# A change to a kernel

A Trainium2 kernel in Tile for eight cores. Each change is traced through the code before it is run; then its result is given, and at the end why.

## The inputs

From the reference program:

~~~python
kernel_name = 'mk_seq_preln_d1_jaxref_r4_24ad5a'
_drawn_inputs = setup_float32
def setup_float32(seed: int=0):
    np.random.seed(seed)
    _w = jnp.asarray
    def _L0_attn_setup():
        import jax, jax.numpy as jnp
        import numpy as np
        import math
        DIM = 256
        NUM_HEADS = 16
        HEAD_DIM = DIM // NUM_HEADS
        MAX_BIAS = 8.0
        SCALE = HEAD_DIM ** (-0.5)
        def _alibi_slopes(n):
            def pow2(n):
                start = 2.0 ** (-2.0 ** (-(math.log2(n) - 3)))
                return [start * start ** i for i in range(n)]
            if math.log2(n).is_integer():
                return pow2(n)
            c = 2 ** math.floor(math.log2(n))
            return pow2(c) + _alibi_slopes(2 * c)[0::2][:n - c]
        def _rotate_half(t):
            t1, t2 = jnp.split(t, 2, axis=-1)
            return jnp.concatenate([-t2, t1], axis=-1)
        key = jax.random.key(0)
        k1, k2, k3, k4 = jax.random.split(key, 4)
        B, N, C = (2, 512, DIM)
        x = jax.random.normal(k1, (B, N, C), dtype=jnp.float32)
        qkv_w = jax.random.normal(k2, (3 * C, C), dtype=jnp.float32) * C ** (-0.5)
        proj_w = jax.random.normal(k3, (C, C), dtype=jnp.float32) * C ** (-0.5)
        proj_b = jax.random.normal(k4, (C,), dtype=jnp.float32) * 0.01
        slopes = jnp.asarray(np.array(_alibi_slopes(NUM_HEADS), dtype=np.float32))
        return {'x': x, 'qkv_w': qkv_w, 'proj_w': proj_w, 'proj_b': proj_b, 'slopes': slopes}
    _L0_attn_in = _L0_attn_setup()
    def _L0_ffn_setup():
        import jax, jax.numpy as jnp
        import numpy as np
        key = jax.random.key(0)
        k1, k2, k3, k4, k5 = jax.random.split(key, 5)
        d_in, d_out, r = (256, 256, 32)
        x = jax.random.normal(k1, (8, 2048, d_in), dtype=jnp.float32)
        W = jax.random.normal(k2, (d_out, d_in), dtype=jnp.float32) * (1.0 / np.sqrt(d_in))
        b = jax.random.normal(k3, (d_out,), dtype=jnp.float32) * 0.01
        V_r = jax.random.normal(k4, (d_in, r), dtype=jnp.float32) * (1.0 / np.sqrt(d_in))
        C = jax.random.normal(k5, (d_out, r), dtype=jnp.float32) * (1.0 / np.sqrt(r))
        return {'x': x, 'W': W, 'b': b, 'V_r': V_r, 'C': C}
    _L0_ffn_in = _L0_ffn_setup()
    _d = {'L0_attn_x': _L0_attn_in['x'], 'L0_attn_qkv_w': _L0_attn_in['qkv_w'], 'L0_attn_proj_w': _L0_attn_in['proj_w'], 'L0_attn_proj_b': _L0_attn_in['proj_b'], 'L0_attn_slopes': _L0_attn_in['slopes'], 'L0_ffn_W': _L0_ffn_in['W'], 'L0_ffn_b': _L0_ffn_in['b'], 'L0_ffn_V_r': _L0_ffn_in['V_r'], 'L0_ffn_C': _L0_ffn_in['C']}
    _x0 = _d['L0_attn_x']
    _d['L0_attn_x'] = jax.random.normal(jax.random.fold_in(jax.random.key(0), 1), (32, 512, 256), dtype=_x0.dtype)
    del _x0
    return _d
def setup_float32(seed=0):
    import zlib
    import numpy as np
    out = dict(_drawn_inputs(seed))
    spreads = {}
    factors = {'L0_attn_proj_b': 6.307, 'L0_ffn_b': 8.0}
    for name, (base, spread) in spreads.items():
        noise = np.random.default_rng([zlib.crc32(name.encode()), seed]).standard_normal(out[name].shape)
        drawn = base * np.exp(spread * noise) if base else spread * noise
        out[name] = jnp.asarray(drawn.astype(out[name].dtype))
    for name, factor in factors.items():
        out[name] = (out[name] * factor).astype(out[name].dtype)
    return out
def setup_inputs():
    return {k: jnp.asarray(v).astype(jnp.bfloat16) for k, v in setup_float32(0).items()}
~~~

## The kernel

This version passes the check below.

~~~python
import numpy as np
import ml_dtypes
from contextlib import ExitStack
import concourse.bass as bass
import concourse.tile as tile
from concourse import mybir
F32 = mybir.dt.float32
BF16 = mybir.dt.bfloat16
ALU = mybir.AluOpType
ACTF = mybir.ActivationFunctionType
ET = mybir.EngineType
NB = 4
H = 16
D = 16
C = 256
S = 512
NBLK = 4
G = 4
P = 128
RING = 48
EPS = 1e-5
NU = NB * G * 16
STEPS = []
while sum(STEPS) < NU:
    STEPS.append(min(3 - len(STEPS) % 2, NU - sum(STEPS)))
NT = len(STEPS)
SHIFT = 6.0
DIAG = 66.0
RC_MIN = 1e-35
RC_MAX = 1e4
G_MAX = 19.0
N_OK = NB * G * NBLK * 4 + G
FORCE_SLOW = False
PARTS = [(0, 2), (2, 1), (3, 1)]
def input_shard_spec():
    return {"L0_attn_x": (("core_a", "core_b", "hbm"), None, None)}
def _trig_table():
    inv_freq = 1.0 / 10000.0 ** (np.arange(0, D, 2, dtype=np.float32) / D)
    freqs = np.arange(S, dtype=np.float32)[:, None] * inv_freq[None, :].astype(np.float32)
    cos = np.tile(np.cos(freqs), (1, 2))
    sin = np.sin(freqs)
    trig = np.concatenate([cos, -sin, sin], axis=1).astype(np.float32)
    trig = trig.reshape(NBLK, P, 32).transpose(1, 0, 2).reshape(P, -1)
    k = np.arange(P, dtype=np.float32)
    m = np.minimum(k[:, None] - k[None, :], 0.0)
    return np.ascontiguousarray(np.concatenate([trig, m], axis=1).astype(np.float32))
def _feature_table():
    tok = np.arange(S)
    qb = tok // P
    rel = (tok % P).astype(np.float32)
    f = np.zeros((S, 2, 32), np.float32)
    for kb in range(3):
        after = (qb > kb).astype(np.float32)
        here = (qb == kb).astype(np.float32)
        f[:, 0, 16 + kb] = -after
        f[:, 1, 16 + kb] = here * (P - rel)
        f[:, 0, 19 + kb] = -after * rel
        f[:, 1, 19 + kb] = here
        f[:, 0, 22 + kb] = -after * P * (qb - kb - 1)
        f[:, 1, 22 + kb] = here
    for kb in range(4):
        here = (qb == kb).astype(np.float32)
        f[:, 0, 25 + kb] = here
        f[:, 1, 25 + kb] = -4.0 * DIAG * here
    f[:, 0, 29] = 1.0
    f[:, 1, 29] = -4.0 * SHIFT
    t = np.broadcast_to(f.reshape(NBLK, P, 2, 1, 32), (NBLK, P, 2, 4, 32))
    t = t.transpose(1, 0, 2, 3, 4).reshape(P, -1)
    return np.ascontiguousarray(t).astype(ml_dtypes.bfloat16)
def kernel(tc: tile.TileContext, ins: dict, outs: list) -> None:
    nc = tc.nc
    with ExitStack() as es:
        _build(tc, nc, ins, outs[0], es)
def _build(tc, nc, ins, out_d, es):
    x_d = ins["L0_attn_x"]
    groups = [list(range(8))]
    cpool = es.enter_context(tc.tile_pool(name="const", bufs=1))
    xpool = es.enter_context(tc.tile_pool(name="xp", bufs=3))
    wpool = es.enter_context(tc.tile_pool(name="work", bufs=2))
    spool = es.enter_context(tc.tile_pool(name="spsum", bufs=1, space=bass.MemoryType.PSUM))
    mpool = es.enter_context(tc.tile_pool(name="mpsum", bufs=3, space=bass.MemoryType.PSUM))
    ident_d = nc.inline_tensor(np.eye(P, dtype=np.float32).astype(ml_dtypes.bfloat16), name="ident_c")
    mask_d = nc.inline_tensor(np.kron(np.eye(8), np.ones((16, 16))).astype(ml_dtypes.bfloat16), name="mask_c")
    trig_d = nc.inline_tensor(_trig_table(), name="trig_c")
    feat_d = nc.inline_tensor(_feature_table(), name="feat_c")
    x_t = {}
    def load_x(b):
        x_t[b] = xpool.tile([P, NBLK, C], BF16, name="x_t")
        nc.sync.dma_start(out=x_t[b][:], in_=x_d[b].rearrange("(k p) c -> p k c", p=P))
    load_x(0)
    ident = cpool.tile([P, P], BF16, name="ident")
    nc.scalar.dma_start(out=ident[:], in_=ident_d[:])
    wq_nat = cpool.tile([P, 6, C], BF16, name="wq_nat")
    wq_v = ins["L0_attn_qkv_w"].rearrange("(j p) c -> p j c", p=P)
    nc.scalar.dma_start(out=wq_nat[:], in_=wq_v)
    trig = cpool.tile([P, NBLK * 32 + P], F32, name="trig")
    nc.sync.dma_start(out=trig[:], in_=trig_d[:])
    sl = cpool.tile([P, H], BF16, name="sl")
    nc.sync.dma_start(out=sl[:], in_=ins["L0_attn_slopes"][:].partition_broadcast(P))
    qk_tok = []
    for g in range(G):
        t = cpool.tile([P, NBLK, 2, 4, 32], BF16, name=f"qk_tok{g}")
        nc.sync.dma_start(out=t[:].rearrange("p a b c d -> p (a b c d)"), in_=feat_d[:])
        qk_tok.append(t)
    pw_nat = cpool.tile([P, 2, C], BF16, name="pw_nat")
    nc.sync.dma_start(out=pw_nat[:], in_=ins["L0_attn_proj_w"].rearrange("(j p) c -> p j c", p=P))
    fw_nat = cpool.tile([P, 2, C], BF16, name="fw_nat")
    nc.sync.dma_start(out=fw_nat[:], in_=ins["L0_ffn_W"].rearrange("(j p) c -> p j c", p=P))
    vc_nat = cpool.tile([P, 2, 2, 32], BF16, name="vc_nat")
    nc.sync.dma_start(out=vc_nat[:, 0], in_=ins["L0_ffn_V_r"].rearrange("(j p) r -> p j r", p=P))
    nc.sync.dma_start(out=vc_nat[:, 1], in_=ins["L0_ffn_C"].rearrange("(j p) r -> p j r", p=P))
    hmask = cpool.tile([P, P], BF16, name="hmask")
    nc.sync.dma_start(out=hmask[:], in_=mask_d[:])
    brow = cpool.tile([P, 2, 2, C], BF16, name="brow")
    one0 = cpool.tile([P, P], BF16, name="one0")
    ones = cpool.tile([P, 1], BF16, name="ones")
    nc.gpsimd.memset(ones[:], 1.0)
    neghalf = cpool.tile([P, NBLK], F32, name="neghalf")
    nc.gpsimd.memset(neghalf[:], -0.5)
    v_aug = [cpool.tile([P, NBLK, H, 32], BF16, name=f"v_aug{i}") for i in range(2)]
    p_ring = cpool.tile([P, RING, S], BF16, name="p_ring")
    e_t = cpool.tile([P, H, P], BF16, name="e_t")
    a_t = cpool.tile([P, H], F32, name="a_t")
    a4 = cpool.tile([P, H], BF16, name="a4")
    wT = cpool.tile([P, 2, 3 * C], BF16, name="wT")
    pT = cpool.tile([P, 2, C], BF16, name="pT")
    fT = cpool.tile([P, 2, C], BF16, name="fT")
    warm = cpool.tile([P, 1], F32, name="warm")
    diag_c = cpool.tile([P, 1], F32, name="diag_c")
    nc.gpsimd.memset(diag_c[:], DIAG)
    rc_all = cpool.tile([P, NB, G, NBLK, 4], F32, name="rc_all")
    cnt = cpool.tile([P, 3], F32, name="cnt")
    tv = trig[:, 0 : NBLK * 32].rearrange("p (k t) -> p k t", k=NBLK)
    mtab = trig[:, NBLK * 32 : NBLK * 32 + P]
    def bank_bf(w=1024):
        return mpool.tile([P, w], BF16, name="ps_bf", tag="m")
    def bank_f():
        return mpool.tile([P, 512], F32, name="ps_f", tag="m")
    lnt = {}
    def ln_st(key, src, k):
        if key not in lnt:
            n = src.shape[1]
            st = wpool.tile([P, n, 6], F32, name=f"st{n}")
            mv = wpool.tile([P, n, 2], F32, name=f"mv{n}")
            ve = wpool.tile([P, n], F32, name=f"ve{n}")
            rs = wpool.tile([P, n], F32, name=f"rs{n}")
            lnt[key] = (st, mv, ve, rs)
        nc.vector.bn_stats(out=lnt[key][0][:, k, :], in_=src[:, k, :])
    def ln_ag(key):
        st, mv, ve, rs = lnt[key]
        n = st.shape[1]
        for k in range(n):
            nc.vector.bn_aggr(out=mv[:, k, :], in_=st[:, k, :])
        nc.vector.tensor_scalar(out=ve[:], in0=mv[:, :, 1], scalar1=EPS, scalar2=None, op0=ALU.add)
    def ln_pow(key):
        st, mv, ve, rs = lnt[key]
        nc.gpsimd.tensor_tensor(out=rs[:], in0=ve[:], in1=neghalf[:, 0 : st.shape[1]], op=ALU.pow)
    def ln_nm(key, src, dst, k):
        st, mv, ve, rs = lnt[key]
        nc.vector.tensor_scalar(out=dst[:, k, :], in0=src[:, k, :], scalar1=mv[:, k, 0:1],
                                scalar2=rs[:, k : k + 1], op0=ALU.subtract, op1=ALU.mult)
    def ln_all(key, src, dst):
        n = src.shape[1]
        for k in range(n):
            ln_st(key, src, k)
        ln_ag(key)
        ln_pow(key)
        for k in range(n):
            ln_nm(key, src, dst, k)
    def transpose_tok(src, dst):
        n = src.shape[1]
        ps = bank_bf()
        for k in range(n):
            for cc in range(2):
                o = (cc * n + k) * P
                nc.tensor.transpose(ps[:, o : o + P], src[:, k, cc * P : (cc + 1) * P], ident[:])
        nc.vector.tensor_copy(dst[:], ps[:, 0 : 2 * n * P].rearrange("p (a b) -> p a b", a=2))
    xn_t, xT, qkT, o_tok = {}, {}, {}, {}
    def A1_norm(b, k):
        if k == 0:
            xn_t[b] = wpool.tile([P, NBLK, C], BF16, name="xn")
        ln_nm(("x", b), x_t[b], xn_t[b], k)
    def A2(b):
        xT[b] = wpool.tile([P, 2, S], BF16, name="xT")
        transpose_tok(xn_t.pop(b), xT[b])
    def A3(b, g):
        ps = bank_f()
        for k in range(NBLK):
            for cc in range(2):
                nc.tensor.matmul(ps[:, k * P : (k + 1) * P], lhsT=xT[b][:, cc, k * P : (k + 1) * P],
                                 rhs=wT[:, cc, g * P : (g + 1) * P], start=cc == 0, stop=cc == 1)
        pv = ps[:].rearrange("p (k h d) -> p k h d", k=NBLK, d=D)
        t1 = wpool.tile([P, NBLK, 8, D], BF16, name="t1")
        t2 = wpool.tile([P, NBLK, 8, D], BF16, name="t2")
        nc.vector.tensor_tensor(out=t1[:], in0=pv, in1=tv[:, :, 0:16].unsqueeze(2).to_broadcast([P, NBLK, 8, D]),
                                op=ALU.mult)
        nc.vector.tensor_tensor(out=t2[:, :, :, 0:8], in0=pv[:, :, :, 8:16],
                                in1=tv[:, :, 16:24].unsqueeze(2).to_broadcast([P, NBLK, 8, 8]), op=ALU.mult)
        nc.vector.tensor_tensor(out=t2[:, :, :, 8:16], in0=pv[:, :, :, 0:8],
                                in1=tv[:, :, 24:32].unsqueeze(2).to_broadcast([P, NBLK, 8, 8]), op=ALU.mult)
        nc.vector.tensor_tensor(out=qk_tok[g][:].rearrange("p k w r e -> p k (w r) e")[:, :, :, 0:16],
                                in0=t1[:], in1=t2[:], op=ALU.add)
    def A4(b, half):
        ps = bank_f()
        for kk in range(2):
            k = half * 2 + kk
            for cc in range(2):
                nc.tensor.matmul(ps[:, kk * C : (kk + 1) * C], lhsT=xT[b][:, cc, k * P : (k + 1) * P],
                                 rhs=wT[:, cc, 512:768], start=cc == 0, stop=cc == 1)
        nc.vector.tensor_copy(v_aug[b % 2][:, half * 2 : half * 2 + 2, :, 0:16],
                              ps[:].rearrange("p (k h d) -> p k h d", k=2, d=D))
    def A5(b, g):
        ps = bank_bf()
        for w in range(2):
            for k in range(NBLK):
                o = w * S + k * P
                nc.tensor.transpose(ps[:, o : o + P], qk_tok[g][:, k, w].rearrange("p r e -> p (r e)"), ident[:])
        qkT[b, g] = wpool.tile([P, 2, S], BF16, name="qkT", bufs=8)
        nc.vector.tensor_copy(qkT[b, g][:], ps[:].rearrange("p (a b) -> p a b", a=2))
    units = []
    where = {}
    for b in range(NB):
        if b < NB - 1:
            for g in range(G):
                for kb in range(NBLK):
                    for r in range(4):
                        for qb in range(NBLK):
                            where[b, g, r, kb, qb] = (len(units), qb * P)
                        units.append((b, g, r, [(kb, 0, S)]))
        else:
            for q0, qn in PARTS:
                kn = 4 // qn
                for g in range(G):
                    first = (q0 // kn) * kn
                    for k0 in [first] + [k for k in range(0, NBLK, kn) if k != first]:
                        kbs = [q0] + [k for k in range(k0, k0 + kn) if k != q0] if qn == 1 else range(k0, k0 + kn)
                        for r in range(4):
                            segs = []
                            for i, kb in enumerate(kbs):
                                for q in range(qn):
                                    where[b, g, r, kb, q0 + q] = (len(units), (i * qn + q) * P)
                                segs.append((kb, q0 * P, qn * P))
                            units.append((b, g, r, segs))
    def qk_triple(t):
        u0 = sum(STEPS[:t])
        n = STEPS[t]
        ps = spool.tile([P, 3 - t % 2, S], F32, name=f"ps_s{3 - t % 2}")
        nseg = max(len(units[u0 + i][3]) for i in range(n))
        for j in range(nseg):
            for i in range(n):
                b, g, r, segs = units[u0 + i]
                if j >= len(segs):
                    continue
                kt = qkT[b, g]
                kb, q0, qn = segs[j]
                nc.tensor.matmul(ps[:, i, j * qn : (j + 1) * qn],
                                 lhsT=kt[32 * r : 32 * r + 32, 1, kb * P : (kb + 1) * P],
                                 rhs=kt[32 * r : 32 * r + 32, 0, q0 : q0 + qn], start=True, stop=True)
        s0 = u0 % RING
        m = min(n, RING - s0)
        nc.scalar.activation(out=p_ring[:, s0 : s0 + m, :], in_=ps[:, 0:m, :], func=ACTF.Exp, scale=0.25)
        if m < n:
            nc.scalar.activation(out=p_ring[:, 0 : n - m, :], in_=ps[:, m:n, :], func=ACTF.Exp, scale=0.25)
    def diag(u):
        b, g, r, segs = units[u]
        s = u % RING
        ev = e_t[:, 4 * g : 4 * g + 4, :]
        offs = []
        o = 0
        for kb, q0, qn in segs:
            if q0 <= kb * P < q0 + qn:
                offs.append(o + kb * P - q0)
            o += qn
        for o in offs:
            blk = p_ring[:, s : s + 4, o : o + P]
            nc.gpsimd.tensor_tensor(out=blk, in0=blk, in1=ev, op=ALU.mult)
    avb = {}
    def AV(b, g, qbs, key):
        if key not in avb:
            avb[key] = mpool.tile([P, NBLK, 4, 32], F32, name="ps_o", tag="m")
        ps = avb[key]
        for qb in qbs:
            for r in range(4):
                for kb in range(NBLK):
                    u, o = where[b, g, r, kb, qb]
                    nc.tensor.matmul(ps[:, qb, r, :], lhsT=p_ring[:, u % RING, o : o + P],
                                     rhs=v_aug[b % 2][:, kb, 4 * g + r, :], start=kb == 0, stop=kb == NBLK - 1)
    def AVn(b, g, q0, qn, key):
        ps = avb.pop(key)
        rc = rc_all[:, b, g, q0 : q0 + qn, :]
        nc.vector.reciprocal(rc, ps[:, q0 : q0 + qn, :, 16])
        ot = o_tok[b, q0]
        nc.vector.tensor_tensor(
            out=ot[:, :, 64 * g : 64 * g + 64].rearrange("p k (r d) -> p k r d", d=D),
            in0=ps[:, q0 : q0 + qn, :, 0:16], in1=rc.unsqueeze(3).to_broadcast([P, qn, 4, D]), op=ALU.mult)
    oT, y_t, hn_t, hT, mine = {}, {}, {}, {}, {}
    def C_ot(b, q0, qn):
        oT[b, q0] = wpool.tile([P, 2, qn * P], BF16, name=f"oT{qn}", bufs=1 if qn == 2 else 2)
        transpose_tok(o_tok.pop((b, q0)), oT[b, q0])
    def proj_half(src, wt, bias, res, dst, dst0, kn):
        ps = bank_f()
        nc.tensor.matmul(ps[:, 0 : kn * C], lhsT=one0[:], rhs=brow[:, bias, 0:kn, :].rearrange("p k c -> p (k c)"),
                         start=True, stop=False)
        for kk in range(kn):
            k = dst0 + kk
            o = kk * C
            for cc in range(2):
                nc.tensor.matmul(ps[:, o : o + C], lhsT=src[:, cc, k * P : (k + 1) * P], rhs=wt[:, cc, :],
                                 start=False, stop=kk == kn - 1 and cc == 1)
        nc.vector.tensor_tensor(out=dst[:, dst0 : dst0 + kn, :],
                                in0=ps[:, 0 : kn * C].rearrange("p (k c) -> p k c", k=kn), in1=res, op=ALU.add)
    def C_proj(b, q0, qn, half):
        if half == 0:
            y_t[b, q0] = wpool.tile([P, qn, C], F32, name=f"y{qn}", bufs=1 if qn == 2 else 2)
        kn = min(2, qn)
        proj_half(oT[b, q0], pT, 0, x_t[b][:, q0 + 2 * half : q0 + 2 * half + kn, :], y_t[b, q0], 2 * half, kn)
    def C_norm(b, q0, qn, k):
        if k == 0:
            hn_t[b, q0] = wpool.tile([P, qn, C], BF16, name=f"hn{qn}", bufs=1 if qn == 2 else 2)
        ln_nm(("y", b, q0), y_t[b, q0], hn_t[b, q0], k)
    def C_ht(b, q0, qn):
        hT[b, q0] = wpool.tile([P, 2, qn * P], BF16, name=f"hT{qn}", bufs=1 if qn == 2 else 2)
        transpose_tok(hn_t.pop((b, q0)), hT[b, q0])
    def C_ffn(b, q0, qn, half, extra=0):
        if half == 0:
            mine[b, q0] = wpool.tile([P, qn * C + extra], BF16, name=f"mine{qn}", bufs=1 if qn == 2 else 2)
        kn = min(2, qn)
        proj_half(hT[b, q0], fT, 1, y_t[b, q0][:, 2 * half : 2 * half + kn, :],
                  mine[b, q0][:, 0 : qn * C].rearrange("p (k c) -> p k c", c=C), 2 * half, kn)
    def C_send(b, q0, qn, extra=0):
        ev = wpool.tile([P, 8, qn * C + extra], BF16, name=f"ev{qn}", bufs=1 if qn > 1 else 2)
        with tc.collective(replica_groups=groups, shared_outs=[ev[:]], sems=1) as cc_:
            (recv,) = cc_.sems
            inc = cc_.remote_dma_broadcast_einops(ev[:], mine[b, q0][:], remote_sem=recv, repeat="R p f -> S p R f")
            cc_.wait_inc(recv, inc, acquire=[ev[:]])
        for r in range(8):
            nc.sync.dma_start(out=out_d[r * NB + b, q0 * P : (q0 + qn) * P].rearrange("(k p) c -> p k c", p=P),
                              in_=ev[:, r, 0 : qn * C].rearrange("p (k c) -> p k c", c=C))
        return ev
    CHK0 = (NB - 1) * G * NBLK * 4
    def chk(rc, col):
        n = rc.free_size()
        m1 = wpool.tile([P, n], F32, name=f"m1_{n}", bufs=1)
        m2 = wpool.tile([P, n], F32, name=f"m2_{n}", bufs=1)
        nc.vector.tensor_scalar(out=m1[:], in0=rc, scalar1=RC_MAX, scalar2=None, op0=ALU.is_le)
        nc.vector.scalar_tensor_tensor(out=m2[:], in0=rc, scalar=RC_MIN, in1=m1[:], op0=ALU.is_ge, op1=ALU.mult,
                                       accum_out=cnt[:, col : col + 1])
    def chk_early():
        chk(rc_all[:, 0 : NB - 1].rearrange("p b g k r -> p (b g k r)"), 0)
        nc.vector.tensor_tensor(out=cnt[:, 0:1], in0=cnt[:, 0:1], in1=cnt[:, 2:3], op=ALU.add)
    def chk_rows():
        chk(rc_all[:, NB - 1].rearrange("p g k r -> p (g k r)"), 1)
    def chk_put():
        nc.vector.tensor_scalar(out=mine[3, 3][:, C : C + 16], in0=cnt[:, 0:1].to_broadcast([P, 16]), scalar1=cnt[:, 1:2],
                                scalar2=float(N_OK), op0=ALU.add, op1=ALU.not_equal)
    gm = cpool.tile([P, 2, G, P], BF16, name="gm")
    def g1():
        ps = bank_f()
        for g in range(G):
            for cc in range(2):
                w = wT[:, cc, g * P : (g + 1) * P]
                nc.tensor.matmul(ps[:, g * P : (g + 1) * P], lhsT=w, rhs=w, start=cc == 0, stop=cc == 1)
        nc.vector.tensor_tensor(out=gm[:, 0], in0=ps[:].rearrange("p (g e) -> p g e", g=G),
                                in1=hmask[:].unsqueeze(1).to_broadcast([P, G, P]), op=ALU.mult)
    def g_sq():
        ps = bank_f()
        for g in range(G):
            nc.tensor.matmul(ps[:, g * P : (g + 1) * P], lhsT=gm[:, 0, g], rhs=gm[:, 0, g], start=True, stop=True)
        nc.vector.tensor_copy(gm[:, 1], ps[:].rearrange("p (g e) -> p g e", g=G))
    def g_chk():
        ps = bank_f()
        for g in range(G):
            nc.tensor.matmul(ps[:, g * P : (g + 1) * P], lhsT=gm[:, 1, g], rhs=gm[:, 1, g], start=True, stop=True)
        gs = wpool.tile([P, G], F32, name="gs")
        nc.vector.tensor_reduce(out=gs[:], in_=ps[:].rearrange("p (g e) -> p g e", g=G), op=ALU.add,
                                axis=mybir.AxisListType.X, apply_absolute_value=True)
        gc = wpool.tile([P, G], F32, name="gc")
        nc.vector.tensor_scalar(out=gc[:], in0=gs[:], scalar1=G_MAX, scalar2=None, op0=ALU.is_le)
        nc.vector.reduce_sum(cnt[:, 2:3], gc[:], axis=mybir.AxisListType.X)
    def flag_of(ev):
        tot = wpool.tile([P, 1], F32, name="tot")
        totb = wpool.tile([P, 1], BF16, name="totb")
        nc.vector.reduce_sum(tot[:], ev[:, :, C], axis=mybir.AxisListType.X)
        nc.vector.tensor_scalar(out=totb[:], in0=tot[:], scalar1=0.0, scalar2=None,
                                op0=ALU.not_equal)
        ps = bank_f()
        nc.tensor.matmul(ps[0:1, 0:1], lhsT=totb[:], rhs=ones[:], start=True, stop=True)
        fl = wpool.tile([1, 1], mybir.dt.int32, name="fl")
        nc.vector.tensor_scalar(out=fl[:], in0=ps[0:1, 0:1], scalar1=-1.0 if FORCE_SLOW else 0.5, scalar2=None,
                                op0=ALU.is_ge)
        return fl
    def slow_path():
        mb = wpool.tile([P, P], BF16, name="mb", bufs=1)
        mN = wpool.tile([P, P], F32, name="mN", bufs=1)
        a32 = wpool.tile([P, H], F32, name="a32", bufs=1)
        nc.vector.tensor_copy(mb[:], mtab)
        nc.vector.tensor_scalar(out=a32[:], in0=sl[:], scalar1=32.0, scalar2=None, op0=ALU.mult)
        ps = bank_bf()
        nc.tensor.transpose(ps[:, 0:P], mb[:], ident[:])
        nc.vector.tensor_copy(mN[:], ps[:, 0:P])
        for b in range(NB):
            load_x(b)
            lnt.clear()
            xn_t[b] = wpool.tile([P, NBLK, C], BF16, name="xn")
            ln_all(("x", b), x_t[b], xn_t[b])
            A2(b)
            A4(b, 0)
            A4(b, 1)
            o_tok[b, 0] = wpool.tile([P, NBLK, C], BF16, name="o_tok4")
            for g in range(G):
                A3(b, g)
                A5(b, g)
                kt = qkT[b, g]
                po = bank_f()
                pov = po[:].rearrange("p (k r e) -> p k r e", k=NBLK, r=4)
                for qb in range(NBLK):
                    for r in range(4):
                        h = 4 * g + r
                        sp = spool.tile([P, 3, S], F32, name="ps_s3")
                        nc.tensor.matmul(sp[:, 0, :], lhsT=kt[32 * r : 32 * r + 32, 0, qb * P : (qb + 1) * P],
                                         rhs=kt[32 * r : 32 * r + 32, 1, :], start=True, stop=True)
                        ss = wpool.tile([P, S], F32, name="ss", bufs=1)
                        nc.vector.tensor_copy(ss[:], sp[:, 0, :])
                        dg = slice(qb * P, (qb + 1) * P)
                        nc.vector.scalar_tensor_tensor(out=ss[:, dg], in0=mN[:], scalar=a32[:, h : h + 1],
                                                       in1=ss[:, dg], op0=ALU.mult, op1=ALU.add)
                        nc.vector.tensor_scalar(out=ss[:, dg], in0=ss[:, dg], scalar1=4.0 * DIAG, scalar2=None,
                                                op0=ALU.add)
                        mx = wpool.tile([P, 1], F32, name="mx")
                        nc.vector.reduce_max(mx[:], ss[:], axis=mybir.AxisListType.X)
                        nc.vector.tensor_scalar(out=mx[:], in0=mx[:], scalar1=-0.25, scalar2=None, op0=ALU.mult)
                        pr = wpool.tile([P, S], BF16, name="pr", bufs=1)
                        nc.scalar.activation(out=pr[:], in_=ss[:], func=ACTF.Exp, scale=0.25, bias=mx[:])
                        pt = bank_bf()
                        for kb in range(NBLK):
                            nc.tensor.transpose(pt[:, kb * P : (kb + 1) * P], pr[:, kb * P : (kb + 1) * P], ident[:])
                        prT = wpool.tile([P, S], BF16, name="prT", bufs=1)
                        nc.vector.tensor_copy(prT[:], pt[:, 0:S])
                        for kb in range(NBLK):
                            nc.tensor.matmul(pov[:, qb, r, :], lhsT=prT[:, kb * P : (kb + 1) * P],
                                             rhs=v_aug[b % 2][:, kb, h, :], start=kb == 0, stop=kb == NBLK - 1)
                avb[b, g] = pov
                AVn(b, g, 0, NBLK, (b, g))
            C_ot(b, 0, 4)
            C_proj(b, 0, 4, 0)
            C_proj(b, 0, 4, 1)
            hn_t[b, 0] = wpool.tile([P, NBLK, C], BF16, name="hn4")
            ln_all(("y", b, 0), y_t[b, 0], hn_t[b, 0])
            C_ht(b, 0, 4)
            C_ffn(b, 0, 4, 0)
            C_ffn(b, 0, 4, 1)
            C_send(b, 0, 4)
    def w_qkv(cc):
        ps = bank_bf()
        for j in range(6):
            nc.tensor.transpose(ps[:, j * P : (j + 1) * P], wq_nat[:, j, cc * P : (cc + 1) * P], ident[:])
        eng = nc.vector.tensor_copy if cc == 0 else nc.scalar.copy
        wv = wT[:, cc, 0:512].rearrange("p (g w e) -> p w g e", g=G, w=2)
        eng(wv, ps[:, 0:512].rearrange("p (w g e) -> p w g e", w=2, g=G))
        eng(wT[:, cc, 512:768], ps[:, 512:768])
    def w_proj():
        ps = bank_bf()
        for cc in range(2):
            for j in range(2):
                o = cc * C + j * P
                nc.tensor.transpose(ps[:, o : o + P], pw_nat[:, j, cc * P : (cc + 1) * P], ident[:])
        nc.vector.tensor_copy(pT[:], ps[:, 0:512].rearrange("p (a b) -> p a b", a=2))
    vcT = cpool.tile([32, 2, C], BF16, name="vcT")
    def w_vc():
        ps = bank_bf()
        for w in range(2):
            for j in range(2):
                o = w * C + j * P
                nc.tensor.transpose(ps[0:32, o : o + P], vc_nat[:, w, j, :], ident[:])
        nc.vector.tensor_copy(vcT[:], ps[0:32, 0:512].rearrange("p (a b) -> p a b", a=2))
    def w_ffn():
        ps = bank_f()
        for cc in range(2):
            for j in range(2):
                o = cc * C + j * P
                nc.tensor.matmul(ps[:, o : o + P], lhsT=fw_nat[:, j, cc * P : (cc + 1) * P], rhs=ident[:],
                                 start=True, stop=False)
                nc.tensor.matmul(ps[:, o : o + P], lhsT=vcT[:, 0, cc * P : (cc + 1) * P],
                                 rhs=vcT[:, 1, j * P : (j + 1) * P], start=False, stop=True)
        nc.vector.tensor_copy(fT[:], ps[:].rearrange("p (a b) -> p a b", a=2))
    def feat_scale(g, eng):
        av = a4[:, 4 * g : 4 * g + 4].unsqueeze(1).unsqueeze(3)
        tq = qk_tok[g][:, :, 0, :, 16:19]
        tk = qk_tok[g][:, :, 1, :, 19:25]
        eng.tensor_tensor(out=tq, in0=tq, in1=av.to_broadcast([P, NBLK, 4, 3]), op=ALU.mult)
        eng.tensor_tensor(out=tk, in0=tk, in1=av.to_broadcast([P, NBLK, 4, 6]), op=ALU.mult)
    with tc.manual_schedule(engines={ET.PE, ET.DVE, ET.Pool, ET.Activation}):
        nc.vector.memset(warm[:], 0.0)
        nc.scalar.activation(out=warm[:], in_=warm[:], func=ACTF.Exp)
        for k in range(NBLK):
            ln_st(("x", 0), x_t[0], k)
        ln_ag(("x", 0))
        ln_pow(("x", 0))
        w_qkv(0)
        w_qkv(1)
        nc.vector.tensor_scalar(out=a_t[:], in0=sl[:], scalar1=8.0, scalar2=None, op0=ALU.mult)
        nc.vector.tensor_scalar(out=a4[:], in0=sl[:], scalar1=32.0, scalar2=None, op0=ALU.mult)
        feat_scale(0, nc.gpsimd)
        for i in range(2):
            nc.gpsimd.memset(v_aug[i][:], 0.0)
            nc.gpsimd.memset(v_aug[i][:, :, :, 16:17], 1.0)
            feat_scale(i + 1, nc.gpsimd)
        feat_scale(3, nc.gpsimd)
        nc.gpsimd.memset(brow[:], 0.0)
        nc.gpsimd.memset(one0[:], 0.0)
        nc.gpsimd.memset(one0[0:1, :], 1.0)
        for kk in range(2):
            nc.sync.dma_start(out=brow[0:1, 0, kk, :], in_=ins["L0_attn_proj_b"][:].unsqueeze(0))
            nc.sync.dma_start(out=brow[0:1, 1, kk, :], in_=ins["L0_ffn_b"][:].unsqueeze(0))
        for k in range(NBLK):
            A1_norm(0, k)
        A2(0)
        A3(0, 0)
        for h in range(H):
            nc.scalar.activation(out=e_t[:, h, :], in_=mtab, func=ACTF.Exp, scale=a_t[:, h : h + 1],
                                 bias=diag_c[:])
        A5(0, 0)
        for b in range(1, 3):
            load_x(b)
        def new_o(b, q0, qn):
            o_tok[b, q0] = wpool.tile([P, qn, C], BF16, name=f"o_tok{qn}", bufs=1 if qn == 2 else 2)
        pieces = {}
        def add(key, fn, args=(), pe=0, dve=0, pool=0, deps=(), bank=None, dl=0.0, rel=0, emit_deps=()):
            pieces[key] = dict(key=key, fn=fn, args=args, pe=pe, dve=dve, pool=pool, deps=list(deps), bank=bank,
                               dl=dl, rel=rel, edeps=list(emit_deps))
        def first_unit(b, g):
            return b * 64 + (g * 16 if b < NB - 1 else g * 4 * PARTS[0][1])
        def last_unit(b, g):
            return b * 64 + (g * 16 + 15 if b < NB - 1 else 48 + g * 4 + 3)
        gap = 64 / 3
        order = [(b, g) for b in range(NB) for g in range(G)]
        qidx = {bg: i for i, bg in enumerate(order)}
        for b in range(NB):
            t0 = b * gap
            if b > 0:
                if b == 3:
                    add(("ld", 3), load_x, (3,), dl=t0 - 20, rel=(b - 1) * 64)
                for k in range(NBLK):
                    add(("xst", b, k), ln_st, (("x", b), x_t.get(b), k), dve=335, dl=t0 - 16,
                        deps=[("ld", 3)] if b == 3 else [], rel=(b - 1) * 64 - 8)
                add(("xag", b), ln_ag, (("x", b),), dve=450, dl=t0 - 15, deps=[("xst", b, k) for k in range(NBLK)])
                add(("xpw", b), ln_pow, (("x", b),), pool=700, dl=t0 - 15, deps=[("xag", b)])
                for k in range(NBLK):
                    add(("xnm", b, k), A1_norm, (b, k), dve=280, dl=t0 - 14, deps=[("xpw", b)])
                add(("A2", b), A2, (b,), pe=530, dve=600, dl=t0 - 12, bank="t", deps=[("xnm", b, k) for k in range(NBLK)])
            for h in range(2):
                add(("A4", b, h), A4, (b, h), pe=530, dve=600, bank="t", dl=t0 + 5 if b == 0 else t0 - 1,
                    deps=[("A2", b)] if b else [], emit_deps=[("AVn", b - 2, G - 1)] if b >= 2 else [])
            for g in range(G):
                if (b, g) == (0, 0):
                    continue
                u = first_unit(b, g)
                add(("A3", b, g), A3, (b, g), pe=530, dve=1620, bank="t", dl=u / 3 - 8,
                    deps=[("A2", b)] if b else [], emit_deps=[("A5", b - 1, g)] if b and (b - 1, g) != (0, 0) else [])
                i = qidx[b, g]
                rel = 0
                if i >= 8:
                    rel = last_unit(*order[i - 8]) + 1
                add(("A5", b, g), A5, (b, g), pe=530, dve=600, bank="t", dl=u / 3 - 6, deps=[("A3", b, g)], rel=rel)
            halves = [(0, NBLK)] if b < NB - 1 else PARTS
            for q0, qn in halves:
                fin = []
                for g in range(G):
                    if b < NB - 1:
                        units_ = [b * 64 + g * 16 + 4 * j for j in range(4)]
                    else:
                        units_ = [b * 64 + q0 * 16 + g * 4 * qn]
                    for u in units_:
                        add(("dg", u), diag, (u,), pool=1150 if b < NB - 1 else 1150 * qn, dl=u / 3, rel=u + 4)
                    key = (b, g, q0)
                    lu = b * 64 + (g * 16 + 15 if b < NB - 1 else (q0 + 0) * 16 + (g + 1) * 4 * qn - 1)
                    dl = lu / 3 + 6
                    for qb in range(q0, q0 + qn):
                        dep = [("dg", u) for u in units_] + [("A4", b, 0), ("A4", b, 1)]
                        if qb > q0:
                            dep.append(("AV", b, g, qb - 1))
                        add(("AV", b, g, qb), AV, (b, g, (qb,), key), pe=410, deps=dep, rel=lu + 1, dl=dl,
                            bank="o" if qb == q0 else "u")
                    dep = [("AV", b, g, qb) for qb in range(q0, q0 + qn)]
                    if g == 0:
                        add(("no", b, q0), new_o, (b, q0, qn), deps=dep, dl=dl)
                    dep.append(("no", b, q0))
                    add(("AVn", b, g) if b < NB - 1 else ("AVn", b, g, q0), AVn, (b, g, q0, qn, key), dve=620, deps=dep,
                        dl=dl, bank="f")
                    fin.append(("AVn", b, g) if b < NB - 1 else ("AVn", b, g, q0))
                if (b, q0) == (NB - 1, PARTS[-1][0]):
                    continue
                d0 = lu / 3 + 6
                nh = (qn + 1) // 2
                kn = min(qn, 2)
                add(("ot", b, q0), C_ot, (b, q0, qn), pe=132 * qn, dve=150 * qn, bank="t", dl=d0, deps=fin)
                for h in range(nh):
                    add(("pj", b, q0, h), C_proj, (b, q0, qn, h), pe=380 * kn, dve=301 * kn, bank="t", dl=d0 + 2,
                        deps=[("ot", b, q0)] + ([("pj", b, q0, h - 1)] if h else []))
                    for k in range(kn):
                        add(("yst", b, q0, 2 * h + k), lambda kk, b=b, q0=q0: ln_st(("y", b, q0), y_t[b, q0], kk),
                            (2 * h + k,), dve=335, dl=d0 + 3, deps=[("pj", b, q0, h)])
                add(("yag", b, q0), ln_ag, (("y", b, q0),), dve=75 * qn + 150, dl=d0 + 4,
                    deps=[("yst", b, q0, k) for k in range(qn)])
                add(("ypw", b, q0), ln_pow, (("y", b, q0),), pool=700, dl=d0 + 4, deps=[("yag", b, q0)])
                for k in range(qn):
                    add(("ynm", b, q0, k), C_norm, (b, q0, qn, k), dve=323, dl=d0 + 5, deps=[("ypw", b, q0)])
                add(("ht", b, q0), C_ht, (b, q0, qn), pe=132 * qn, dve=150 * qn, bank="t", dl=d0 + 6,
                    deps=[("ynm", b, q0, k) for k in range(qn)])
                for h in range(nh):
                    add(("ff", b, q0, h), C_ffn, (b, q0, qn, h), pe=380 * kn, dve=301 * kn, bank="t", dl=d0 + 8,
                        deps=[("ht", b, q0)] + ([("ff", b, q0, h - 1)] if h else []))
                add(("sd", b, q0), C_send, (b, q0, qn), dl=d0 + 9, deps=[("ff", b, q0, h) for h in range(nh)])
        add(("wp",), w_proj, pe=265, dve=300, bank="t", dl=20)
        add(("wv",), w_vc, pe=265, dve=300, bank="t", dl=21)
        add(("wf",), w_ffn, pe=530, dve=600, bank="t", dl=22, deps=[("wv",)])
        add(("g1",), g1, pe=530, dve=600, bank="t", dl=50, rel=90)
        add(("g2",), g_sq, pe=265, dve=600, bank="t", dl=52, deps=[("g1",)])
        add(("g3",), g_chk, pe=265, dve=800, bank="t", dl=54, deps=[("g2",)])
        add(("ce",), chk_early, dve=700, dl=75, deps=[("g3",), ("AVn", 2, 3)])
        pieces[("pj", 0, 0, 0)]["deps"].append(("wp",))
        pieces[("ff", 0, 0, 0)]["deps"].append(("wf",))
        done = {}
        act_end = {-1: 0.0, -2: 0.0}
        u_start = [sum(STEPS[:i]) for i in range(NT + 1)]
        step_of = [i for i in range(NT) for _ in range(STEPS[i])]
        exp_of = lambda u: act_end[step_of[u]]
        pe = dve = pool = 0.0
        banks = [0.0, 0.0, 0.0]
        nalloc = 0
        own = {}
        n = 0
        LAT = 200.0
        def ready_at(p):
            r = 0.0
            for d in p["edeps"]:
                if d not in done:
                    return None
            for d in p["deps"]:
                if d not in done:
                    return None
                r = max(r, done[d])
            if p["rel"] > 0:
                if p["rel"] > u_start[n]:
                    return None
                r = max(r, exp_of(min(p["rel"], NU) - 1) + 100)
            return r
        def ring_ok(n):
            for u in range(u_start[n], u_start[n + 1]):
                if u >= RING:
                    b, g, r, segs = units[u - RING]
                    qb = segs[0][1] // P
                    k = ("AVn", b, g) if b < NB - 1 else ("AVn", b, g, qb)
                    if k not in done:
                        return False
            return True
        def qkt_ready(n):
            r = 0.0
            for u in range(u_start[n], u_start[n + 1]):
                b, g = units[u][0], units[u][1]
                if (b, g) == (0, 0):
                    continue
                if ("A5", b, g) not in done:
                    return None
                r = max(r, done["A5", b, g])
            return r
        guard = 0
        while pieces or n < NT:
            guard += 1
            assert guard < 20000, (n, list(pieces)[:20])
            events = []
            cand = []
            for p in pieces.values():
                if p["pool"]:
                    r = ready_at(p)
                    if r is not None:
                        cand.append((r, p["dl"], p))
            cand = [c for c in cand if c[0] <= pe]
            if cand:
                cand.sort(key=lambda c: (c[2]["key"][0] == "dg", c[0]))
                r, _, p = cand[0]
                p["fn"](*p["args"])
                pool = max(pool, r) + p["pool"]
                done[p["key"]] = pool + LAT
                del pieces[p["key"]]
                continue
            qk_possible = False
            if n < NT and ring_ok(n):
                q = qkt_ready(n)
                if q is not None:
                    qk_possible = True
                    q = max(q, act_end[n - 2] + 150)
                    if q <= pe + 30:
                        qk_triple(n)
                        pe = max(pe, q) + 390
                        act_end[n] = max(act_end[n - 1] + 20, pe + LAT) + 51 + 427 * STEPS[n]
                        n += 1
                        continue
                    events.append(q)
            limit = 1e18
            if n < NT:
                limit = max(act_end[n - 1] - LAT - 390, act_end[n - 2] + 150)
            best = None
            for p in pieces.values():
                if p["pool"]:
                    continue
                r = ready_at(p)
                if r is None:
                    continue
                if p["pe"]:
                    if p["bank"] in ("t", "o"):
                        r = max(r, banks[nalloc % 3])
                    if r > pe + 30:
                        events.append(r)
                        continue
                    late = pe + p["pe"] > limit + 100
                    if late and qk_possible:
                        events.append(limit + 1)
                        continue
                    rank = (late, p["dl"])
                elif p["dve"]:
                    r = max(r, dve - 100)
                    if r > pe + 30:
                        events.append(r)
                        continue
                    rank = (False, p["dl"] - 3)
                else:
                    if r > pe + 30:
                        events.append(r)
                        continue
                    rank = (False, -1.0)
                if best is None or rank < best[0]:
                    best = (rank, p)
            if best is not None:
                p = best[1]
                p["fn"](*p["args"])
                if p["key"] == ("ld", 3):
                    for k in range(NBLK):
                        pieces["xst", 3, k]["args"] = (("x", 3), x_t[3], k)
                f = pe
                if p["pe"]:
                    pe += p["pe"]
                    f = pe + LAT
                if p["dve"]:
                    dve = max(dve, f) + p["dve"]
                    f = dve + LAT
                if p["key"][0] == "ld":
                    f += 3000
                done[p["key"]] = f
                if p["bank"] == "t":
                    banks[nalloc % 3] = f
                    nalloc += 1
                elif p["bank"] == "o":
                    held = nalloc % 3
                    banks[held] = 1e15
                    nalloc += 1
                    own[p["key"][1], p["key"][2]] = held
                elif p["bank"] == "f":
                    banks[own.pop((p["key"][1], p["key"][2]))] = f
                del pieces[p["key"]]
                continue
            for p in pieces.values():
                if p["pool"]:
                    r = ready_at(p)
                    if r is not None:
                        events.append(r)
            events = [e for e in events if e > pe]
            assert events, (n, pe, list(pieces)[:30])
            pe = min(events)
        chk_rows()
        C_ot(3, 3, 1)
        C_proj(3, 3, 1, 0)
        hn_t[3, 3] = wpool.tile([P, 1, C], BF16, name="hn1")
        ln_all(("y", 3, 3), y_t[3, 3], hn_t[3, 3])
        C_ht(3, 3, 1)
        C_ffn(3, 3, 1, 0, 16)
        chk_put()
        evl = C_send(3, 3, 1, 16)
        fl = flag_of(evl)
    bad = nc.values_load(fl[0:1, 0:1], min_val=0, max_val=1)
    with tc.If(bad > 0):
        slow_path()
~~~

## The check

Each version is built for the chip and then run in the instruction-level simulator with its race detector on. The run must end, and the outputs must be finite and agree with the reference within bounds. A version can fail by a data race, a semaphore race, a deadlock, NaN or inf, wrong values, a read of memory that it has not written, or a refusal by the build. The simulator fills memory that was never written with NaN and refuses most reads of bytes that still belong to an earlier tile. Tile gives a tile its slot at its first write; tiles of one tag take their slots in the order in which the code first writes them, while other ready work may be reordered; a deadlock over slots is found when the kernel is built. The race detector takes semaphore waits and drains, with what follows from them, as order. Queue order serves between TensorE's matmuls and transposes, except in the row-tile case below; on another engine it does not order a compute instruction's write after an earlier compute instruction's read, whatever the distance. It also counts as data races, when nothing orders them, two engines on one PSUM bank and 32-partition quadrant, reads included; two matmuls from different row tiles of one tiling mode into one bank and quadrant; and two Pool instructions in which different Q7 cores both read or both write the same 16 partitions, the cores being counted from each operand's start partition. A wait on an engine's compute instruction covers its earlier compute instructions. Most reads of SBUF or PSUM bytes last written under another tensor's name are refused, padding included.

## Change 1, to the kernel above

~~~diff
--- before.py
+++ after.py
@@ -78,7 +78,7 @@
     xpool = es.enter_context(tc.tile_pool(name="xp", bufs=3))
     wpool = es.enter_context(tc.tile_pool(name="work", bufs=2))
     spool = es.enter_context(tc.tile_pool(name="spsum", bufs=1, space=bass.MemoryType.PSUM))
-    mpool = es.enter_context(tc.tile_pool(name="mpsum", bufs=3, space=bass.MemoryType.PSUM))
+    mpool = es.enter_context(tc.tile_pool(name="mpsum", bufs=1, space=bass.MemoryType.PSUM))
     ident_d = nc.inline_tensor(np.eye(P, dtype=np.float32).astype(ml_dtypes.bfloat16), name="ident_c")
     mask_d = nc.inline_tensor(np.kron(np.eye(8), np.ones((16, 16))).astype(ml_dtypes.bfloat16), name="mask_c")
     trig_d = nc.inline_tensor(_trig_table(), name="trig_c")
@@ -132,10 +132,17 @@
     cnt = cpool.tile([P, 3], F32, name="cnt")
     tv = trig[:, 0 : NBLK * 32].rearrange("p (k t) -> p k t", k=NBLK)
     mtab = trig[:, NBLK * 32 : NBLK * 32 + P]
+    pick = {"next": None, "rr": 0}
+    def mtag():
+        i = pick["next"]
+        if i is None:
+            i = pick["rr"]
+            pick["rr"] = (i + 1) % 3
+        return f"m{i}"
     def bank_bf(w=1024):
-        return mpool.tile([P, w], BF16, name="ps_bf", tag="m")
+        return mpool.tile([P, w], BF16, name="ps_bf", tag=mtag())
     def bank_f():
-        return mpool.tile([P, 512], F32, name="ps_f", tag="m")
+        return mpool.tile([P, 512], F32, name="ps_f", tag=mtag())
     lnt = {}
     def ln_st(key, src, k):
         if key not in lnt:
@@ -277,7 +284,7 @@
     avb = {}
     def AV(b, g, qbs, key):
         if key not in avb:
-            avb[key] = mpool.tile([P, NBLK, 4, 32], F32, name="ps_o", tag="m")
+            avb[key] = mpool.tile([P, NBLK, 4, 32], F32, name="ps_o", tag=mtag())
         ps = avb[key]
         for qb in qbs:
             for r in range(4):
@@ -627,7 +634,6 @@
         exp_of = lambda u: act_end[step_of[u]]
         pe = dve = pool = 0.0
         banks = [0.0, 0.0, 0.0]
-        nalloc = 0
         own = {}
         n = 0
         LAT = 200.0
@@ -709,7 +715,7 @@
                     continue
                 if p["pe"]:
                     if p["bank"] in ("t", "o"):
-                        r = max(r, banks[nalloc % 3])
+                        r = max(r, min(banks))
                     if r > pe + 30:
                         events.append(r)
                         continue
@@ -733,6 +739,8 @@
                     best = (rank, p)
             if best is not None:
                 p = best[1]
+                held = banks.index(min(banks))
+                pick["next"] = held
                 p["fn"](*p["args"])
                 if p["key"] == ("ld", 3):
                     for k in range(NBLK):
@@ -748,12 +756,9 @@
                     f += 3000
                 done[p["key"]] = f
                 if p["bank"] == "t":
-                    banks[nalloc % 3] = f
-                    nalloc += 1
+                    banks[held] = f
                 elif p["bank"] == "o":
-                    held = nalloc % 3
                     banks[held] = 1e15
-                    nalloc += 1
                     own[p["key"][1], p["key"][2]] = held
                 elif p["bank"] == "f":
                     banks[own.pop((p["key"][1], p["key"][2]))] = f
@@ -767,6 +772,7 @@
             events = [e for e in events if e > pe]
             assert events, (n, pe, list(pieces)[:30])
             pe = min(events)
+        pick["next"] = None
         chk_rows()
         C_ot(3, 3, 1)
         C_proj(3, 3, 1, 0)
~~~

### Trace

1. Hunks in order.
 - `mpool` goes from `bufs=3` to `bufs=1`.
 - A `pick` dict and `mtag()` return tag `m0`, `m1` or `m2`; `bank_bf` and `bank_f` use it in place of the single tag `"m"`.
 - The `ps_o` tile in `AV` uses `mtag()` too.
 - `nalloc` is removed from the scheduler's state.
 - The bank ready time becomes `min(banks)`.
 - Before a chosen piece runs, `held = banks.index(min(banks))` and `pick["next"] = held`.
 - The "t" and "o" bookkeeping writes `banks[held]`.
 - After the loop `pick["next"] = None`, which returns `mtag()` to its round robin.

2. PSUM space. `spool` has `bufs=1` and two names: `ps_s3` of `[P, 3, 512]` F32 is 3 banks, and `ps_s2` of `[P, 2, 512]` is 2 banks. Each `mpool` tile is 2 KiB per partition: 1024 BF16, 512 F32, or 4·4·32 = 512 F32. That is one bank each. Three tags with one slot make 3 banks. The total is 8, which is what the Trainium skill's PSUM page gives per partition. Space is unchanged from three slots of one tag.

3. Allocations before the scheduler loop. `pick["next"]` is None, so `rr` drives: `w_qkv(0)` takes m0, `w_qkv(1)` m1, `A2(0)` m2, `A3(0, 0)` m0, `A5(0, 0)` m1. `rr` ends at 2. Each of these tiles is filled and evacuated inside its own function, so when m0 is taken again by `A3(0, 0)`, the earlier tile's last reader (the copy `eng(wT[:, cc, 512:768], ...)`) is already emitted. No cycle arises here.

4. Scheduler loop, the "t" pieces. Does any of them allocate more than once, or keep its bank after returning? `A2`, `C_ot` and `C_ht` call `transpose_tok`, with one `bank_bf()`. `A3`, `A4`, `A5`, `proj_half`, `w_proj`, `w_vc`, `w_ffn`, `g1`, `g_sq` and `g_chk` each make one. All read the bank out before they return, so the next tile of that tag follows a finished set of accessors in code order.

5. Scheduler loop, the held accumulators. The first `AV` of a key has `bank="o"`, and `held` is computed before `p["fn"]` runs, so the tag handed to the `ps_o` tile equals the index set to `banks[held] = 1e15`. Later quarter blocks have `bank="u"`, and they depend on the first, so `key not in avb` is false and nothing is allocated. `AVn` has `bank="f"` and restores `banks[own.pop(...)]`. Could a "t" piece take the held tag meanwhile? `min(banks)` avoids 1e15 unless all three are held; then `r > pe + 30` blocks it, while "u" and "f" pieces remain free to run. A held tag is therefore not reused before its `AVn` is emitted.

 One middle trip: with `banks = [f0, 1e15, f2]` and f0 < f2, an `A3` gets index 0 and tag m0, and `banks[0]` takes the new time. Tag and model agree.

 Pool pieces (`diag`, `ln_pow`) and `qk_triple` run without updating `pick["next"]`, but they do not call `mtag()`. Pieces with no bank set it and do not use it.

 Is `own`, keyed by `(b, g)` alone, at risk in batch 3, where one group has three parts? An overlap would need the part (2, 1) of a group to start its `AV` before the `AVn` of part (0, 2). The earlier part carries the smaller deadline, and the keys and deadlines are not edited. This cannot be fully counted by hand, but nothing printed shows it happening.

6. The tail after the loop. `pick["next"] = None`, `rr` is 2. `C_ot` takes m2, `C_proj` m0, `C_ht` m1, `C_ffn` m2, and `flag_of` takes m0. All `ps_o` tiles have had their `AVn`, since the loop ends only when `pieces` is empty. `rr` ends at 1. `flag_of` keeps no bank after `fl` is computed.

7. `slow_path`, which is traced into the build whatever the flag's value turns out to be, because `with tc.If(bad > 0): slow_path()` is Python code that emits its instructions. `pick["next"]` is still None, so the tags go round robin from `rr = 1`:
 - `ps = bank_bf()` for `mb`: m1.
 - b = 0: `A2(b)` m2, `A4(b, 0)` m0, `A4(b, 1)` m1.
 - g = 0: `A3` m2, `A5` m0.
 - `po = bank_f()`: m1.
 - qb = 0, r = 0: `pt = bank_bf()` m2.
 - r = 1: `pt` m0.
 - r = 2: `pt` m1.

8. Is `po` still live when the third `pt` asks for m1? `po` is written by `nc.tensor.matmul(pov[:, qb, r, :], lhsT=prT[...], ...)` in all 16 (qb, r) trips, and read by `AVn(b, g, 0, NBLK, (b, g))` only after both loops. Its release comes after those accessors. Tag m1 has a single slot (`bufs=1`).

 The chain: the `pt` of trip (0, 2) gets its slot at its first write, the transpose `nc.tensor.transpose(pt[:, ...], pr[...], ident[:])`. That write needs `po`'s slot released. The release needs every matmul into `pov`, including the one of trip (0, 2), and then `AVn`. That matmul reads `prT`, which is copied from `pt[:, 0:S]`, which the blocked transpose should fill. The cycle is closed.

9. Can reordering escape it? `po` is first written at trip (0, 0), before the m1 `pt`, so `po` owns the slot first. `slow_path` stands outside the `manual_schedule` block, so other ready work may move, but each edge in step 8 is a data dependency or a slot release, and none of them can be moved. With one tag of three slots, `po` would hold one and the successive `pt` tiles could cycle through the other two; with a fixed tag per tile that freedom is gone. The other two slots, m0 and m2, are free at that point but belong to other tags.

 Does the shift differ if `rr` started elsewhere? `po` at index i is followed by i+1, i+2, i, so the third `pt` always meets it. The finding does not depend on the count in steps 3 and 6.

10. Remaining places. The rest of `slow_path` (`C_ot`, `C_proj`, `C_ht`, `C_ffn`) uses a bank only within each call. No new operand or engine appears; bank addresses differ only by tag, and the tracking of accesses by tile stays in force, so no race or stale read is introduced by the edits.

11. Weighing. The main path looks consistent: model index, tag and release agree. The slow path's `po` collides with the third `pt` in one single-slot tag, on every schedule, and that cycle over slots is met while the kernel is being built, before any simulation and whether or not the branch would be taken. The doubt about `own` in step 5 is only possible, not shown. The forecast is a deadlock reported by the build.

Verdict before the run: it deadlocks (chance of passing: 3 in 100).

### Result

The version deadlocked.

~~~text
concourse.bass_interp.DeadlockException: Deadlock detected!
Tile x_t_8014 (needed by I-8015, InstDMACopy from kernel.py::89) is waiting for a slot of tag 'x_t' (without tag= or offset=, a tile's tag is its name) of pool 'xp' (bufs=3); all of that tag's slots are held by x_t_3055, x_t_4708, x_t_6361.
Tile ps_bf_3182 (needed by I-3183, InstMatmult from kernel.py::443) is waiting for a slot of tag 'm1' of pool 'mpsum' (bufs=1); all of that tag's slots are held by ps_f_3126.
Tile ps_s3_3237 (needed by I-3238, InstMatmult from kernel.py::427) is waiting for a slot of tag 'ps_s3' (without tag= or offset=, a tile's tag is its name) of pool 'spsum' (bufs=1); all of that tag's slots are held by ps_s3_3215.
Tile ss_3217 (needed by I-3218, InstTensorCopy from kernel.py::430) is waiting for a slot of tag 'ss' (without tag= or offset=, a tile's tag is its name) of pool 'work' (bufs=1); all of that tag's slots are held by ss_3195.
Tile pr_3202 (needed by I-3203, InstActivation from kernel.py::440) is waiting for a slot of tag 'pr' (without tag= or offset=, a tile's tag is its name) of pool 'work' (bufs=1); all of that tag's slots are held by pr_3180.
If the tiles on a line above must be live at the same time, raise bufs= for their tag or give some of them another tag.
Core 0, ins I-3184, InstMatmult from kernel.py::443 deadlocked waiting for instruction I-3183, InstMatmult from kernel.py::443 to start in instruction I-3184
Core 0, ins I-3185, InstMatmult from kernel.py::443 deadlocked waiting for instruction I-3183, InstMatmult from kernel.py::443 to start in instruction I-3185
Core 0, ins I-3188, InstTensorCopy from kernel.py::445 deadlocked waiting for instruction I-3184, InstMatmult from kernel.py::443 to complete in instruction I-3188
Core 0, ins I-3188, InstTensorCopy from kernel.py::445 deadlocked waiting for instruction I-3186, InstMatmult from kernel.py::443 to complete in instruction I-3188
[cut]
~~~

## Trying a fix

Step 8 found this: ps_bf_3182, waiting at kernel.py::443 for m1 (bufs=1), is the third `pt`; holder ps_f_3126 is `po`. The x_t, ps_s3, ss and pr lines are followers. `po` needs one tag to itself until `AVn`, with `pt` alternating over the other two.

~~~diff
--- before.py
+++ after.py
@@ -419,4 +419,5 @@
                 A5(b, g)
                 kt = qkT[b, g]
+                pick["next"] = 0
                 po = bank_f()
                 pov = po[:].rearrange("p (k r e) -> p k r e", k=NBLK, r=4)
@@ -439,4 +440,5 @@
                         pr = wpool.tile([P, S], BF16, name="pr", bufs=1)
                         nc.scalar.activation(out=pr[:], in_=ss[:], func=ACTF.Exp, scale=0.25, bias=mx[:])
+                        pick["next"] = 1 + r % 2
                         pt = bank_bf()
                         for kb in range(NBLK):
@@ -449,4 +451,5 @@
                 avb[b, g] = pov
                 AVn(b, g, 0, NBLK, (b, g))
+                pick["next"] = None
             C_ot(b, 0, 4)
             C_proj(b, 0, 4, 0)
~~~

In each group `po` keeps m0 while the 16 `pt` tiles alternate between m1 and m2, each copied to `prT` before its tag returns. After `AVn` the round robin resumes, and its users evacuate within their calls. PSUM stays at 3 + 2 + 3 = 8 banks. The `own` doubt of step 5 is weak: an overwritten key would have raised at its second pop. A race in the newly ordered main path, hidden by the deadlock, remains the chief risk. Chance of passing: 90 in 100.

The patched version passed the check.

The pass confirms that giving `po` the tag m0 to itself, with `pt` on m1 and m2, removes the cycle, and the run met no race or wrong value. The build orders `slow_path` in every case, but the simulator executes it only where the flag is set, so unless it was set the pass says nothing of the values on that path. It was not run on a chip. The patch cures the fault and keeps the main path's bank choice. It gives up the free rotation inside each slow-path group: every group's `po` now waits for the previous one's release of m0.

## Why change 1 failed

The deciding rule comes from the code and the message: a tag with `bufs=1` has one slot, and a tile that asks for it waits for the holder's release, even when the slots of other tags are free.

Before change 1 the single tag `"m"` with `bufs=3` protected these lines: while `po` held one slot, each `pt` could take whichever of the other two was released.

On a chip. The build stops while the instructions are being ordered, so no program exists and nothing reaches a chip.

The trace in hindsight. The forecast was right, by the true cause. Steps 7 and 8 decided it, by counting the rotation through to the third `pt`, and step 9 rightly showed that the rotation's start does not matter. The open doubt of step 5, whether `own` keyed by `(b, g)` could overlap between parts of the last batch, did not bite. That step named too few cases: parts (2, 1) and (3, 1) of a group share the key as well, so an overlap would not need part (0, 2). An overlap would overwrite the key, and the second `own.pop` would raise while the code is traced, before any deadlock report. The patched version leaves that bookkeeping and `held` unchanged and passes.

To carry over. When one tag with several slots is split into one-slot tags chosen by a fixed rotation, follow every tile that stays live across a loop, in rarely taken branches too, and check that no tile inside that loop rotates onto its tag.
